# Second layer: level flag gathered across partitions through TensorE and PSUM, with the SP and GpSimd schedules rearranged around it

A Trainium2 kernel in raw Bass, reviewed for correctness before it was run.

## The reference

~~~python
import numpy as np
import jax
import jax.numpy as jnp
def _softmax(x, axis=-1):
    return jax.nn.softmax(x, axis=axis)
def _gelu(x):
    return jax.nn.gelu(x, approximate=True)
def _silu(x):
    return jax.nn.silu(x)
def _sigmoid(x):
    return jax.nn.sigmoid(x)
def _layernorm(x, axis=-1, eps=1e-5):
    m = jnp.mean(x, axis=axis, keepdims=True)
    v = jnp.var(x, axis=axis, keepdims=True)
    return (x - m) / jnp.sqrt(v + eps)
def _scatter_add(tgt, idx, src, axis=0):
    return tgt.at[idx].add(src)
def _segment_sum(src, seg, n):
    return jax.ops.segment_sum(src, seg, n)
kernel_name = 'mk_adj_resnorm_d2_adj_256_79423f'
def setup_inputs(seed: int = 0):
    np.random.seed(seed)
    _w = jnp.asarray
    def _rec_inputs():
        import jax
        import jax.numpy as jnp
        _gk = jax.random.key(seed)
        x = -0.000929 + 1 * jax.random.normal(jax.random.fold_in(_gk, 1), (4096, 256), jnp.float32)
        _a = jax.random.bernoulli(jax.random.fold_in(_gk, 2), 0.00390625, (4096, 4096))
        _a = jnp.logical_or(_a, jnp.eye(4096, dtype=bool))
        _af = _a.astype(jnp.float32)
        adj = _af
        return x, adj
    x, adj = _rec_inputs()
    def _L0_gnn_setup():
        import jax, jax.numpy as jnp
        import numpy as np
        N, F_IN, F_OUT, H = (4096, 256, 64, 4)
        ALPHA = -0.2
        key = jax.random.key(seed)
        ks = jax.random.split(key, 7)
        inputs = jax.random.normal(ks[0], (N, F_IN), dtype=jnp.float32)
        adj = jax.random.bernoulli(ks[1], 0.015, (N, N)).astype(jnp.float32)
        adj = jnp.maximum(adj, jnp.eye(N, dtype=jnp.float32))
        xav = lambda k, shape, gain: jax.random.uniform(k, shape, jnp.float32, -1.0, 1.0) * (gain * np.sqrt(6.0 / (shape[0] + shape[1])))
        W = xav(ks[2], (F_IN, F_OUT * H), 1.414)
        a = xav(ks[3], (2 * F_OUT, H), 1.414)
        bias = jax.random.normal(ks[4], (1, F_OUT * H), dtype=jnp.float32) * 0.02
        res_w = xav(ks[5], (F_IN, F_OUT * H), 1.0)
        res_b = jax.random.normal(ks[6], (F_OUT * H,), dtype=jnp.float32) * 0.02
        return {'inputs': inputs, 'adj': adj, 'W': W, 'a': a, 'bias': bias, 'res_w': res_w, 'res_b': res_b}
    _L0_gnn_all = _L0_gnn_setup()
    _L0_gnn_in = {k: v for k, v in _L0_gnn_all.items() if k in ('W', 'a', 'bias', 'res_w', 'res_b', )}
    del _L0_gnn_all
    def _L1_gnn_setup():
        import jax, jax.numpy as jnp
        import numpy as np
        D_IN = 256
        D_ATTN = 64
        STEPS = 2
        TOP_P = 0.9
        TAU = 1.0
        LN_EPS = 1e-05
        N_NODES = 8192
        def _top_p_attention(X, W1, W2, W3):
            q = X @ W1.T @ W2.T
            k = X @ W3.T
            logits = q @ k.T / TAU
            probs = jax.nn.softmax(logits, axis=-1)
            idx = jnp.argsort(-probs, axis=-1)
            sp = jnp.take_along_axis(probs, idx, axis=-1)
            cs = jnp.cumsum(sp, axis=-1)
            keep_sorted = cs - sp < TOP_P
            rows = jnp.arange(probs.shape[0])[:, None]
            mask = jnp.zeros(probs.shape, dtype=bool).at[rows, idx].set(keep_sorted)
            A = probs * mask
            return A / jnp.maximum(A.sum(-1, keepdims=True), 1e-12)
        key = jax.random.key(seed)
        ks = jax.random.split(key, 8)
        N, d, da, steps = (N_NODES, D_IN, D_ATTN, STEPS)
        X = jax.random.normal(ks[0], (N, d), dtype=jnp.float32)
        S = jax.random.uniform(ks[1], (N, N), dtype=jnp.float32)
        W1 = jax.random.normal(ks[2], (da, d), dtype=jnp.float32) / np.sqrt(d)
        W2 = jax.random.normal(ks[3], (da, da), dtype=jnp.float32) / np.sqrt(da)
        W3 = jax.random.normal(ks[4], (da, d), dtype=jnp.float32) / np.sqrt(d)
        U1 = jax.random.normal(ks[5], (steps, d, d), dtype=jnp.float32) / np.sqrt(d)
        U2 = jax.random.normal(ks[6], (steps, d, d), dtype=jnp.float32) / np.sqrt(d)
        ln_g = jnp.ones((d,), dtype=jnp.float32)
        ln_b = jnp.zeros((d,), dtype=jnp.float32)
        return {'X': X, 'S': S, 'W1': W1, 'W2': W2, 'W3': W3, 'U1': U1, 'U2': U2, 'ln_g': ln_g, 'ln_b': ln_b}
    _L1_gnn_all = _L1_gnn_setup()
    _L1_gnn_in = {k: v for k, v in _L1_gnn_all.items() if k in ('W1', 'W2', 'W3', 'U1', 'U2', 'ln_g', 'ln_b', )}
    del _L1_gnn_all
    return {
        "x": x,
        "adj": adj,
        "L0_gnn_W": _L0_gnn_in["W"],
        "L0_gnn_a": _L0_gnn_in["a"],
        "L0_gnn_bias": _L0_gnn_in["bias"],
        "L0_gnn_res_w": _L0_gnn_in["res_w"],
        "L0_gnn_res_b": _L0_gnn_in["res_b"],
        "L1_gnn_W1": _L1_gnn_in["W1"],
        "L1_gnn_W2": _L1_gnn_in["W2"],
        "L1_gnn_W3": _L1_gnn_in["W3"],
        "L1_gnn_U1": _L1_gnn_in["U1"],
        "L1_gnn_U2": _L1_gnn_in["U2"],
        "L1_gnn_ln_g": _L1_gnn_in["ln_g"],
        "L1_gnn_ln_b": _L1_gnn_in["ln_b"],
    }
def reference(x, adj, L0_gnn_W, L0_gnn_a, L0_gnn_bias, L0_gnn_res_w, L0_gnn_res_b, L1_gnn_W1, L1_gnn_W2, L1_gnn_W3, L1_gnn_U1, L1_gnn_U2, L1_gnn_ln_g, L1_gnn_ln_b):
    import jax
    import jax.numpy as jnp
    def _L0_gnn_ref(inputs, adj, W, a, bias, res_w, res_b):
        import jax, jax.numpy as jnp
        import numpy as np
        N, F_IN, F_OUT, H = (4096, 256, 64, 4)
        ALPHA = -0.2
        h = inputs @ W
        hr = h.reshape(N, F_OUT, H)
        s_src = jnp.einsum('nfh,fh->nh', hr, a[:F_OUT])
        s_dst = jnp.einsum('nfh,fh->nh', hr, a[F_OUT:])
        e = s_src[:, None, :] + s_dst[None, :, :]
        e = jnp.where(e >= 0, e, ALPHA * e)
        att = jax.nn.softmax(e * adj[:, :, None], axis=1)
        out = jnp.einsum('ijh,jfh->ihf', att, hr)
        out = out.reshape(N, H * F_OUT)
        out = out + bias
        out = out + inputs @ res_w + res_b
        return out
    def _L1_gnn_ref(X, S, W1, W2, W3, U1, U2, ln_g, ln_b):
        import jax, jax.numpy as jnp
        import numpy as np
        D_IN = 256
        D_ATTN = 64
        STEPS = 2
        TOP_P = 0.9
        TAU = 1.0
        LN_EPS = 1e-05
        N_NODES = 8192
        def _top_p_attention(X, W1, W2, W3):
            q = X @ W1.T @ W2.T
            k = X @ W3.T
            logits = q @ k.T / TAU
            probs = jax.nn.softmax(logits, axis=-1)
            idx = jnp.argsort(-probs, axis=-1)
            sp = jnp.take_along_axis(probs, idx, axis=-1)
            cs = jnp.cumsum(sp, axis=-1)
            keep_sorted = cs - sp < TOP_P
            rows = jnp.arange(probs.shape[0])[:, None]
            mask = jnp.zeros(probs.shape, dtype=bool).at[rows, idx].set(keep_sorted)
            A = probs * mask
            return A / jnp.maximum(A.sum(-1, keepdims=True), 1e-12)
        N = X.shape[0]
        R = S + jnp.eye(N, dtype=X.dtype)
        R = R / R.sum(-1, keepdims=True)
        Z = jnp.zeros_like(X)
        Xf = X
        Xa = X
        for n in range(STEPS):
            A = _top_p_attention(Xa, W1, W2, W3)
            Xf = R @ Xf
            Xa = A @ Xa
            Z = Z + Xf @ U1[n].T + Xa @ U2[n].T
        h = X + Z
        mu = h.mean(-1, keepdims=True)
        var = jnp.mean((h - mu) ** 2, axis=-1, keepdims=True)
        return (h - mu) / jnp.sqrt(var + LN_EPS) * ln_g + ln_b
    x = _layernorm(x + _L0_gnn_ref(x, adj, L0_gnn_W, L0_gnn_a, L0_gnn_bias, L0_gnn_res_w, L0_gnn_res_b), axis=-1)
    x = _layernorm(x + _L1_gnn_ref(x, adj, L1_gnn_W1, L1_gnn_W2, L1_gnn_W3, L1_gnn_U1, L1_gnn_U2, L1_gnn_ln_g, L1_gnn_ln_b), axis=-1)
    return x
_drawn_inputs = setup_inputs
def setup_inputs(seed=0):
    import zlib
    import numpy as np
    out = dict(_drawn_inputs(seed))
    spreads = {'L1_gnn_ln_g': (1.0, 0.2), 'L1_gnn_ln_b': (0.0, 0.1)}
    factors = {}
    for name, (base, spread) in spreads.items():
        noise = np.random.default_rng([zlib.crc32(name.encode()), seed]).standard_normal(out[name].shape)
        drawn = base * np.exp(spread * noise) if base else spread * noise
        out[name] = jnp.asarray(drawn.astype(out[name].dtype))
    for name, factor in factors.items():
        out[name] = (out[name] * factor).astype(out[name].dtype)
    return out
~~~

## The kernel before

This version passed the check below.

Parts that the change does not touch are left out, as marked.

~~~python
from contextlib import ExitStack
import numpy as np
import concourse.bass as bass
from concourse import mybir
F32 = mybir.dt.float32
F32R = mybir.dt.float32r
ALU = mybir.AluOpType
ACT = mybir.ActivationFunctionType
AX = mybir.AxisListType
I32 = mybir.dt.int32
RMAX = bass.bass_isa.ReduceOp.max
TOP_P = 0.9
SLOPE = -0.2
EPS = 1e-5
H = 4
NCHUNK = (32, 16)
NSORT = (64, 48)
GEO = (0, 6)
ACT_LEVELS = 3
BISECT = 42
def gat_topp_kernel(nc, xT, x, adj, adjTb, Wp, WT, aT, res_w, bias, res_b, ident, sel,
                    W1, W2T, W3T, U1T, U2T, ln_g, ln_b, out):
    N = adj.shape[0]
    NT = N // 128
    TBK = min(8, NT)
    NCH = NT // TBK
    CW = TBK * 128
    NL = N // 512
    NU = NT * H
    NC8 = NCHUNK[0] * 8
    NS = NSORT[0]
    LV = GEO[1]
    UB = 3
    PTR = 5
    LSP = 3 * N // 8
    ATR = 4
    AJR = 3
    XA = 257
    NQ = N // 512
    HT = NT // 2
    CT = 4
    RLEAD = 0
    fslot = {max(HT + m - RLEAD + 1, 2 * m + 4): m for m in range(HT)}
    LAST = max(fslot)
    def pairs_in(n):
        if n < 0:
            return [0]
        if n == 0:
            return list(range(1, RLEAD + 1))
        return [n + RLEAD] if n + RLEAD < NT else []
    ctx = ExitStack()
    with ctx:
        class Region:
            def __init__(self, base, at=0):
                self.base = base
                self.at = at
            def take(self, *shape):
                n = int(np.prod(shape))
# ... lines 59 to 66 left out
        ps = ctx.enter_context(nc.psum_tensor("ps", [128, 4096], F32))
        def bank(b, n=1):
            return ps[:, 512 * b:512 * (b + n)]
        def sem(name):
            return ctx.enter_context(nc.semaphore(name))
        CST = 288
        cb = ctx.enter_context(nc.sbuf_tensor("cb", [128, CST], F32))
        with nc.sbuf_tensor("b0", [128, 52700], F32) as b0:
            pass
        with nc.sbuf_tensor("pad", [128, 41500], F32), nc.sbuf_tensor("hr", [128, N + 512], F32R) as hr:
            pass
        kr = ctx.enter_context(nc.sbuf_tensor("kr", [128, N // 2 + 256], F32))
        b1 = ctx.enter_context(nc.sbuf_tensor("b1", [128, 50600], F32))
# ... lines 80 to 107 left out
        WA = p0.take(2, 264)
        RW = p0.take(2, 256)
        WTs = p0.take(4, 256)
        aTs = p0.take(8)
        WD = p0.take(2, 40)
# ... lines 113 to 119 left out
        KT = kr[:, 0:N // 2]
# ... lines 121 to 125 left out
        V = r1.take(max(N, 2048))[:, 0:N]
# ... lines 127 to 137 left out
        tst = r1.take(2)
        cand = r1.take(2, NC8)
        cand2 = r1.take(NC8)
        srt = r1.take(NS)
        csum = r1.take(NS)
        notk = r1.take(NS)
        vv = r1.take(NS)
        onesr = r1.take(NS)
        m8 = r1.take(2, 8)
        sm = r1.take(20)
        am = r1.take(16)
        at_t = r1.take(2)
        iota = r1.take(16)
        lev = r1.take(5)
        levr = r1.take(5)
        levi = r1.take(1).bitcast(I32)
        w8 = r1.take(3, 8)
        zE = r1.take(3)
        prs = r1.take(2, XA)
        pos = r1.take(XA)
        pq = r1.take(2, 4)
        xan = r1.take(2, 256)
        xz = r1.take(4, 128)
        pzs = r1.take(256)
        hin = r1.take(256)
        hh = r1.take(256)
        gxs = hin
        yr = r1.take(2, 256)
        gxi = r1.take(2, 256)
        u1 = b1[:, r1.at:r1.at + 1024].rearrange("p (a b) -> p a b", a=2)
        w1s = b1[:, r1.at + 1024:r1.at + 1280]
# ... lines 169 to 177 left out
        y0_d = nc.dram_tensor("y0_d", [N, 256], F32).ap()
        X_d = nc.dram_tensor("X_d", [N, 256], F32).ap()
        gx_d = nc.dram_tensor("gx_d", [N, 256], F32).ap()
        y_d = nc.dram_tensor("y_d", [N, 256], F32).ap()
        z_d = nc.dram_tensor("z_d", [N, 256], F32).ap()
        xa_d = nc.dram_tensor("xa_d", [N, 256], F32).ap()
        h_d = nc.dram_tensor("h_d", [N, 256], F32).ap()
# ... lines 185 to 258 left out
        def _(sp):
# ... lines 260 to 318 left out
            for n in range(NT + 3):
                if n >= 1 and n + 1 < NT:
                    sp.wait_ge(g["gx"], n + 2)
                    ld(tile_of(gx_d, n + 1), gxs, g["gd"])
# ... lines 323 to 329 left out
            for i in range(2):
                sp.wait_ge(g["xd"][i], 16 * HT)
            sp.wait_ge(g["nz"], 16 * NT)
            barrier(sp, kS[0])
            g = st[1]
            chunked(xa, xa_d)
            ld(u2, U2T[1].rearrange("(k p) n -> p k n", p=128), s_l1)
            def adjchunk(q):
                if q >= 2 * NT * NCH:
                    return
                if q >= AJR:
                    sp.wait_ge(g["R"], q - AJR + 1)
                t, c = divmod(q, NCH)
                ld(aj[:, q % AJR], adjTb[t % NT][:, c * CW:(c + 1) * CW], g["aj"][q % AJR])
            def gxload(p):
                if p < HT:
                    for i in range(2):
                        ld(gxi[:, i, :], tile_of(gx_d, 2 * p + i), g["gi"])
            def adjpairs(n):
                for p in pairs_in(n):
                    for q in range(2 * p * NCH, 2 * (p + 1) * NCH):
                        adjchunk(q + AJR)
            gxload(0)
            adjpairs(-1)
            for n in range(LAST + 4):
                for p in pairs_in(n - 1):
                    for i in range(2):
                        r = 2 * p + i
                        sp.wait_ge(g["yd"], r + 1)
                        ld(tile_of(y_d if r < NT else z_d, r % NT), yr[:, i, :], g["ys"])
                    gxload(p + 1)
                if 3 <= n < NT + 3:
                    sp.wait_ge(g["acc"], n - 2)
                    ld(tile_of(h_d, n - 3), hh, g["nz"])
                if 2 <= n < NT + 2:
                    ld(hin, tile_of(h_d, n - 2), g["hi"])
                if n - 3 in fslot:
                    m = fslot[n - 3]
                    for i in range(2):
                        sp.wait_ge(g["fo"], 2 * m + i + 1)
                        ld(tile_of(out, 2 * m + i), fin[:, (2 * m + i) % 6, :], g["fd"])
                if n in fslot:
                    m = fslot[n]
                    if m >= 3:
                        sp.wait_ge(g["fd"], 32 * (m - 2))
                    if m >= 1:
                        sp.wait_ge(g["fa"], 2 * m)
                    if m >= 2:
                        sp.wait_ge(g["f1"], 2 * (m - 1))
                    sp.wait_ge(g["nz"], 16 * (2 * m + 2))
                    sp.wait_ge(g["ys"], 16 * (NT + 2 * m + 2))
                    for i in range(2):
                        r = 2 * m + i
                        ld(fin[:, r % 6, :], tile_of(h_d, r), g["fi"])
                        ld(finz[:, i, :], tile_of(z_d, r), g["fi"])
                        ld(finx[:, r % 4, :], tile_of(X_d, r), g["fi"])
                if HT in pairs_in(n):
                    sp.wait_ge(g["ys"], 16 * NT)
                    sp.wait_ge(g["R"], NT * NCH)
                    chunked(xf, y_d)
                adjpairs(n)
            sp.wait_ge(g["fd"], 16 * NT)
            barrier(sp, kS[1])
        @block.gpsimd
        def _(po):
            nc.gpsimd.memset(ones, 1.0)
            nc.gpsimd.memset(mone, -1.0)
            nc.gpsimd.memset(ahalf, 0.5)
            nc.gpsimd.memset(mhalf, -0.5).then_inc(s_ms, 1)
            barrier(po, kA)
            for tt in range(NT):
                po.wait_ge(s_ve, tt + 1)
                nc.gpsimd.tensor_tensor(rstd[:, 0:1], veps[:, 0:1], mhalf, ALU.pow).then_inc(s_rs, 1)
            barrier(po, kB)
            for k in range(LV):
                e = 2.0 ** -min(k + 2, LV)
                nc.gpsimd.memset(exps[:, 0, k:k + 1], e)
                nc.gpsimd.memset(exps[:, 1, k:k + 1], -e if k < LV - 1 else 0.0)
            for i in range(16):
                last = nc.gpsimd.memset(iota[:, i:i + 1], float(i))
# ... lines 410 to 418 left out
            for s in range(2):
                g = st[s]
                def levels(n):
                    po.wait_ge(g["lv"], n + 1)
                    nc.gpsimd.partition_all_reduce(levr, lev, 128, RMAX).then_inc(g["lr"], 1)
                def bracket(t):
                    a = lambda i: ptm[:, i:i + 1]
                    Z = zsum(s, t)
# ... lines 427 to 459 left out
                def accumulate(t):
# ... lines 461 to 463 left out
                    if s == 1:
                        po.wait_ge(g["hi"], 16 * (t + 1))
                    tt(hh, pzs, xa[:, t, 0:256] if s == 0 else hin, ALU.add).then_inc(g["acc"], 1)
                def r_post(p):
                    for i in range(2):
# ... lines 469 to 480 left out
                def norm(r, dst, sem_):
# ... lines 482 to 485 left out
                    return ts(dst, fin[:, r % 6, :], a[:, 8:9], a[:, 9:10], ALU.mult, ALU.add)
                def final_add(m):
                    po.wait_ge(g["fi"], 16 * 6 * (m + 1))
                    for i in range(2):
                        f = fin[:, (2 * m + i) % 6, :]
                        tt(f, f, finz[:, i, :], ALU.add).then_inc(g["fa"], 1)
                def final_first(m):
                    for r in (2 * m, 2 * m + 1):
                        f = fin[:, r % 6, :]
                        plink(norm(r, f, g["s1"]))
                        plink(tt(f, f, gb[:, 0, :], ALU.mult))
                        plink(tt(f, f, gb[:, 1, :], ALU.add))
                        tt(f, f, finx[:, r % 4, :], ALU.add).then_inc(g["f1"], 1)
                def final_second(m):
                    for r in (2 * m, 2 * m + 1):
                        norm(r, fin[:, r % 6, :], g["s2"]).then_inc(g["fo"], 1)
                if s == 1:
                    bracket(0)
                    bracket(1)
                for n in range(LAST + 3 if s else NT + 2):
                    if s == 0 and n < NT:
                        levels(n)
                    if s == 1:
                        for p in pairs_in(n - 1):
                            r_post(p)
                    if 1 <= n <= NT:
                        scale_a(n - 1)
                    if 2 <= n <= NT + 1:
                        accumulate(n - 2)
                    if s == 1:
                        if n - 2 in fslot:
                            final_second(fslot[n - 2])
                        if n - 1 in fslot:
                            final_first(fslot[n - 1])
                        if n < NT:
                            levels(n)
                        if n in fslot:
                            final_add(fslot[n])
                        if n + 2 < NT:
                            bracket(n + 2)
                barrier(po, kS[s])
        @block.tensor
        def _(pe):
            mm = nc.tensor.matmul
            pe.wait_ge(s_c, 16 * 8)
            for h in range(4):
                for k in range(2):
                    o = bank(0)[:, k * 8 + 2 * h:k * 8 + 2 * h + 2]
                    last = mm(o, WTs[0:64, h, k * 128:(k + 1) * 128], aTs[0:64, 2 * h:2 * h + 2], start=True, stop=True)
            last.then_inc(s_wa, 1)
            pe.wait_ge(s_wab, 1)
            pe.wait_ge(s_x0, 16)
            for c in range(NL):
                if c >= 2:
                    pe.wait_ge(s_lo, c - 1)
                for k in range(2):
                    last = mm(bank(1 + c % 2)[0:40, :], WD[:, k, :], xT_s[:, k, c * 512:(c + 1) * 512],
                              start=(k == 0), stop=(k == 1))
                last.then_inc(s_sr, 1)
            pe.wait_ge(s_lo, NL)
            pe.wait_ge(s_sel, 1)
            for i in range(2 * NL):
                h, c = divmod(i, NL // 2)
                if i >= 2:
                    pe.wait_ge(s_sdc, i - 1)
                for d in range(2):
                    last = mm(bank(1 + 2 * (i % 2) + d), selR[0:40, h * 128:(h + 1) * 128],
                              hr[0:40, (2 * c + d) * 512:(2 * c + d + 1) * 512], start=True, stop=True)
                last.then_inc(s_sd, 1)
            pe.wait_ge(s_sdc, 2 * NL)
            for t in range(NT):
                if t >= 2:
# ... lines 558 to 621 left out
            for s in range(2):
                g = st[s]
                lc = [0]
                rc = [0]
                def lslot():
                    i = lc[0]
                    lc[0] += 1
                    if i >= 3:
                        pe.wait_ge(g["el"], i - 2)
                    return bank(2 * (i % 3), 2)
                def rslot():
# ... lines 633 to 677 left out
                def logits(t):
                    pe.wait_ge(g["qd"], t + 1)
                    for c in range(NL // 2):
                        b = lslot()
                        w = slice(c * 512, (c + 1) * 512)
                        for d in range(2):
                            p = slice(64 * d, 64 * d + 64)
                            last = mm(b[:, 512 * d:512 * d + 512], qT[p, t % 2, :], KT[p, w], start=True, stop=True)
                        last.then_inc(g["pl"], 1)
                def zx(tz, tx):
                    if tz is not None:
                        pe.wait_ge(g["xs"], tz + 1)
                    b = lslot()
                    for k in range(2):
# ... lines 692 to 694 left out
                        if tx is not None:
                            last = nc.tensor.transpose(b[:, (2 + k) * 128:(3 + k) * 128],
                                                       xa[:, tx, k * 128:(k + 1) * 128], ident_s)
                    last.then_inc(g["pl"], 1)
                    return lc[0]
                def mq(tz, tx, at_):
                    pe.wait_ge(g["el"], at_)
                    b = lslot()
                    for k in range(2):
                        if tz is not None:
                            last = mm(b[:, 0:256], xz[:, k, :], u2[:, k, :], start=(k == 0), stop=(k == 1))
                    for k in range(2):
                        if tx is not None:
                            last = mm(b[:, 256:384], Mq[:, k, :], xz[:, 2 + k, :],
                                      start=(k == 0), stop=(k == 1))
                    last.then_inc(g["pl"], 1)
                def gx(tx):
                    b = lslot()
                    for k in range(2):
                        last = mm(b[:, 0:512], xz[:, 2 + k, :], u1[:, k, :], start=(k == 0), stop=(k == 1))
                    last.then_inc(g["pl"], 1)
                tat = {}
                def Tr(t):
                    pe.wait_ge(g["mask"], t + 1)
                    for c in range(NCH):
                        o = lslot()
                        tat[t * NCH + c] = lc[0]
                        for b in range(TBK):
                            j = c * TBK + b
                            last = nc.tensor.transpose(o[:, b * 128:(b + 1) * 128],
                                                       scores(s, t)[:, j * 128:(j + 1) * 128], ident_s)
                        last.then_inc(g["pl"], 1)
                def AV(t):
                    o = rslot()
                    for c in range(NCH):
                        q = t * NCH + c
                        pe.wait_ge(g["el"], tat[q])
                        for b in range(TBK):
                            j = c * TBK + b
                            last = mm(o[:, 0:XA], at[:, q % ATR, b, :], xa[:, j, :],
                                      start=(j == 0), stop=(j == NT - 1))
                        last.then_inc(g["av"], 1)
                for t in range(2):
                    mq(None, t, zx(None, t))
                    if s == 0:
                        gx(t)
                logits(0)
                if s == 1:
                    pe.wait_ge(s_l1, 16 * 10)
                    mq(None, 2, zx(None, 2))
                    logits(1)
                    Rmul(1)
                for n in range(NT + 2):
                    tz = n - 2 if n >= 2 else None
                    tx = n + 2 + s if n + 2 + s < NT else None
                    if 1 <= n <= NT:
                        Tr(n - 1)
                    if n + 1 + s < NT:
                        logits(n + 1 + s)
                    zm = tz is not None or tx is not None
                    if zm:
                        a = zx(tz, tx)
                    if 1 <= n <= NT:
                        AV(n - 1)
                    if zm:
                        mq(tz, tx, a)
                    if s == 0 and tx is not None:
                        gx(tx)
                    if s == 1:
                        for p in pairs_in(n):
                            Rmul(2 * p)
                            Rmul(2 * p + 1)
                barrier(pe, kS[s])
        @block.scalar
        def _(ac):
            act = nc.scalar.activation
            ac.wait_ge(s_c, 16 * 8)
            act(selR[0:40, :], selF[0:40, :], ACT.Copy).then_inc(s_sel, 1)
            for c in range(NL):
                ac.wait_ge(s_sr, c + 1)
                act(hr[0:40, c * 512:(c + 1) * 512], bank(1 + c % 2)[0:40, :], ACT.Copy).then_inc(s_hi, 1)
            for i in range(2 * NL):
                h, c = divmod(i, NL // 2)
                ac.wait_ge(s_sd, i + 1)
                act(sd_s[:, h, c * 1024:(c + 1) * 1024], bank(1 + 2 * (i % 2), 2), ACT.Copy).then_inc(s_sdc, 1)
            for t in range(NT):
                ac.wait_ge(s_pm, t + 1)
                act(h_s[:, t, :], bank(3 + t % 2)[:, 0:256], ACT.Copy).then_inc(s_hc, 1)
                act(ssc[:, t, :], bank(3 + t % 2)[:, 256:264], ACT.Copy).then_inc(s_hc, 1)
            barrier(ac, kA)
            def linear(u):
                t, h = divmod(u, 4)
                if u >= UB:
                    ac.wait_ge(s_t, (u - UB + 1) * NCH)
                act(ub[:, u % UB, LSP:N], sd_s[:, h, LSP:N], ACT.Identity,
                    bias=ssc[:, t, 2 * h:2 * h + 1]).then_inc(s_e, 1)
# ... lines 791 to 800 left out
            def out_turned(t):
                ac.wait_ge(s_pv, (4 * t + 4) * NCH)
                if t >= 1:
                    ac.wait_ge(s_of, t)
                act(ots, bank(6 + t % 2), ACT.Copy).then_inc(s_ot, 1)
            linear(0)
            linear(1)
# ... lines 808 to 827 left out
            for s in range(2):
                g = st[s]
                def kev(q):
                    ac.wait_ge(g["km"], q + 1)
                    d, c = divmod(q, NQ // 2)
                    p = slice(64 * d, 64 * d + 64)
                    act(KT[p, c * 512:(c + 1) * 512], bank(2 + q % 2)[p, :], ACT.Copy).then_inc(g["kk"], 1)
                for q in range(NQ):
                    ac.wait_ge(g["kt"], q + 1)
                    if q >= 2:
                        ac.wait_ge(g["km"], q - 1)
                    for k in range(2):
                        act(xt4[:, q % 2, k, :], bank(4 * (q % 2) + k), ACT.Copy).then_inc(g["kc"], 1)
                    if q >= 1:
                        kev(q - 1)
# ... lines 843 to 845 left out
                def slot():
                    i = lc[0]
                    lc[0] += 1
                    ac.wait_ge(g["pl"], i + 1)
                    return bank(2 * (i % 3), 2)
                def logit_ev(t):
                    e2 = scores(s, t).rearrange("p (d n) -> p d n", d=2)
                    for c in range(NL // 2):
                        act(e2[:, :, c * 512:(c + 1) * 512], slot().rearrange("p (d n) -> p d n", d=2),
                            ACT.Copy).then_inc(g["el"], 1)
                def zx_ev(tz, tx):
                    b = slot()
                    lo = 0 if tz is not None else 256
                    hi = 512 if tx is not None else 256
                    act(xz.rearrange("p a b -> p (a b)")[:, lo:hi], b[:, lo:hi], ACT.Copy).then_inc(g["el"], 1)
                def mq_ev(tz, tx):
                    b = slot()
                    if tz is not None:
# ... lines 864 to 870 left out
                    ac.sem_inc(g["el"], 1)
                def gx_ev(tx):
                    b = slot()
                    act(xf[:, tx, 0:256], b[:, 0:256], ACT.Copy)
                    if tx >= 1:
                        ac.wait_ge(g["gd"], 16 * tx)
                    alink(act(gxs, b[:, 256:512], ACT.Copy))
                    ac.sem_inc(g["gx"], 1)
# ... lines 879 to 919 left out
                def av_ev(t):
                    ac.wait_ge(g["av"], (t + 1) * NCH)
                    if t >= 1:
                        ac.wait_ge(g["xs"], t)
                    alink(act(pos, ring()[:, 0:XA], ACT.Copy))
                    ac.sem_inc(g["po"], 1)
                    ac.sem_inc(g["rv"], 1)
                def r_ev(r):
                    ac.wait_ge(g["R"], (r + 1) * NCH)
                    if r >= 2:
                        ac.wait_ge(g["yd"], r - 1)
                    alink(act(prs[:, r % 2, :], ring()[:, 0:XA], ACT.Copy))
                    ac.sem_inc(g["rd"], 1)
                    ac.sem_inc(g["rv"], 1)
                if s == 1:
                    r_ev(0)
                for t in range(2):
                    zx_ev(None, t)
                    mq_ev(None, t)
                    if s == 0:
                        gx_ev(t)
                def acts(t, items, n):
                    items = list(items)
                    for k in range(1, ACT_LEVELS + 1):
                        if t < NT:
                            level(t, k)
                        if k == 2:
                            if 1 <= n <= NT:
                                av_ev(n - 1)
                            if n >= 2 or n + 3 < NT:
                                mq_ev(n - 2 if n >= 2 else None, n + 3 if n + 3 < NT else None)
                    for r in items[:1]:
                        r_ev(r)
                    if n + 2 < NT:
                        expo(n + 2)
                    for r in items[1:]:
                        r_ev(r)
                logit_ev(0)
                expo(0)
                if s == 1:
                    zx_ev(None, 2)
                    mq_ev(None, 2)
                    logit_ev(1)
                    expo(1)
                    r_ev(1)
                for n in range(NT + 2):
                    tz = n - 2 if n >= 2 else None
                    tx = n + 2 + s if n + 2 + s < NT else None
                    if 1 <= n <= NT:
                        for c in range(NCH):
                            q = (n - 1) * NCH + c
                            if q >= ATR:
                                ac.wait_ge(g["av"], q - ATR + 1)
                            act(at[:, q % ATR].rearrange("p a b -> p (a b)"), slot()[:, 0:CW],
                                ACT.Copy).then_inc(g["el"], 1)
                    if n + 1 + s < NT:
                        logit_ev(n + 1 + s)
                    zm = tz is not None or tx is not None
                    if zm:
                        zx_ev(tz, tx)
# ... lines 980 to 992 left out
        def _(ve):
# ... lines 994 to 1001 left out
            ve.wait_ge(s_c, 16 * 8)
            v.tensor_tensor(ident2, ident_s[:, 0:64], ident_s[:, 64:128], ALU.add).then_inc(s_i2, 1)
            ve.wait_ge(s_wa, 1)
            link(v.tensor_copy(WA[:, :, 256:264], bank(0)[:, 0:16].rearrange("p (k n) -> p k n", k=2)))
# ... lines 1006 to 1016 left out
            for t in range(NT):
                ve.wait_ge(s_pm, t + 1)
                ve.wait_ge(s_xi[t % 4], 16 * (t // 4 + 1))
                if t >= 4:
                    ve.wait_ge(s_y0[t % 4], 16 * (t // 4))
                v.tensor_tensor(yo[:, t % 4, :], bank(5 + t % 2)[:, 0:256], xi[:, t % 4, :], ALU.add).then_inc(s_yo, 1)
                ve.wait_ge(s_yo, 2 * t + 1)
                v.tensor_tensor(yo[:, t % 4, :], yo[:, t % 4, :], bb[:, 0, :], ALU.add).then_inc(s_yo, 1)
# ... lines 1025 to 1045 left out
            def masked(u):
                t, h = divmod(u, 4)
                b = ub[:, u % UB, :]
                if u >= UB:
                    ve.wait_ge(s_t, (u - UB + 1) * NCH)
                link(v.tensor_scalar(b[:, 0:LSP], sd_s[:, h, 0:LSP], ssc[:, t, 2 * h:2 * h + 1], None, ALU.add))
                ve.wait_ge(s_e, u + 1)
# ... lines 1053 to 1077 left out
            for s in range(2):
# ... lines 1079 to 1081 left out
                def rmax(t):
                    ve.wait_ge(g["el"], eat[t])
                    link(v.max(m8[:, t % 2, :], scores(s, t)))
                    v.tensor_scalar(sm[:, t % 2:t % 2 + 1], m8[:, t % 2, 0:1], -1.0, None,
                                    ALU.mult).then_inc(g["mx"], 1)
                def cmax(t):
                    E = scores(s, t)
                    CK = N // NCHUNK[0]
                    for c in range(NL // 2):
                        ve.wait_ge(g["el"], eat[t] - NL // 2 + 1 + c)
                        for lo_ in (c * 512, N // 2 + c * 512):
                            for k in range(lo_ // CK, (lo_ + 512) // CK):
# ... lines 1094 to 1115 left out
                def search(t):
                    E = scores(s, t)
                    VN = V[:, 0:N]
                    Z = zsum(s, t)
                    r = GEO[s]
                    if r:
# ... lines 1122 to 1142 left out
                        CK = N // NCHUNK[s]
# ... lines 1144 to 1156 left out
                def threshold(t):
                    nso = NSORT[s]
                    cs = cand[:, t % 2 if s == 0 else 0, 0:8 * NCHUNK[s]]
                    if s == 0:
                        ve.wait_ge(g["xp"], t + 1)
                        v.tensor_scalar(theta, zsum(s, t), TOP_P, None, ALU.mult)
                        v.memset(ghi, 0.0)
                    link(v.tensor_reduce(c8, cs.rearrange("p (c e) -> p c e", e=8)[:, :, 7], AX.X, ALU.max))
                    link(v.tensor_tensor_scan(csum[:, 0:nso], onesr[:, 0:nso], srt[:, 0:nso], ghi, ALU.mult, ALU.add))
                    link(v.scalar_tensor_tensor(out=notk[:, 0:nso], in0=srt[:, 0:nso], scalar=theta, in1=csum[:, 0:nso], op0=ALU.add,
                                                op1=ALU.is_le))
                    v.tensor_scalar(lev[:, 1:2], notk[:, nso - 1:nso], -2.0, 2.0, ALU.mult, ALU.add)
                    v.tensor_scalar(lev[:, 4:5], notk[:, 0:1], 2.0, None, ALU.mult)
                    link(v.scalar_tensor_tensor(out=vv[:, 0:nso], in0=notk[:, 0:nso], scalar=2.0, in1=srt[:, 0:nso], op0=ALU.mult, op1=ALU.max))
                    link(v.tensor_reduce(t_, vv[:, 0:nso], AX.X, ALU.min))
                    v.tensor_scalar(lev[:, 0:1], c8, t_, 2.0, ALU.is_ge, ALU.mult)
                    v.tensor_scalar(csum[:, 0:nso], srt[:, 0:nso], t_, 0.0, ALU.is_equal, ALU.add, accum_out=nt_)
                    link(v.tensor_scalar(notk[:, 0:nso], vv[:, 0:nso], t_, 0.0, ALU.is_equal, ALU.add, accum_out=r_))
                    if s == 1:
                        link(v.scalar_tensor_tensor(out=r_, in0=nt_, scalar=r_, in1=r_, op0=ALU.is_gt, op1=ALU.mult))
                        v.tensor_scalar(cut, r_, 0.0, 2.0 ** -24, ALU.is_gt, ALU.mult)
                    h8 = 4 * NCHUNK[s]
                    link(v.tensor_scalar(csum[:, 0:h8] if h8 <= nso else cand2[:, 0:h8], cs[:, 0:h8], t_, 0.0, ALU.is_equal, ALU.add,
                                         accum_out=rl))
                    if s == 1:
                        v.scalar_tensor_tensor(out=cut, in0=cut, scalar=1.0 - 2.0 ** -24, in1=t_, op0=ALU.add,
                                               op1=ALU.mult)
                    link(v.tensor_scalar(rl, rl, r_, None, ALU.min))
                    link(v.tensor_scalar(rr, rl, -1.0, r_, ALU.mult, ALU.add))
                    link(v.tensor_scalar(part, rl, rr, None, ALU.max))
                    v.tensor_scalar(lev[:, 2:3], part, 16.5, 2.0, ALU.is_ge, ALU.mult)
                    if s == 0:
                        v.tensor_scalar(lev[:, 3:4], nt_, r_, None, ALU.is_gt).then_inc(g["lv"], 1)
                    else:
                        v.tensor_scalar(lev[:, 3:4], part, 8.5, None, ALU.is_ge).then_inc(g["lv"], 1)
                def mark(sync, t, j):
                    io = iota[:, 8 * j:8 * j + 8]
                    v.tensor_scalar(w8[:, 0, :], io, rl, t_, ALU.is_lt, ALU.mult)
                    sync(v.tensor_scalar(w8[:, 1, :], io, rr, t_, ALU.is_lt, ALU.mult))
                    src = scores(s, t) if j == 0 else V
                    HN = N // 2
                    v.match_replace(out=V[:, 0:HN], in_to_replace=w8[:, 0, :], in_values=src[:, 0:HN], imm_value=2.0)
                    sync(v.match_replace(out=V[:, HN:N], in_to_replace=w8[:, 1, :], in_values=src[:, HN:N],
                                         imm_value=2.0))
                def exact(E):
                    VN = V[:, 0:N]
                    def G_of(x, o):
                        inner(v.scalar_tensor_tensor(out=VN, in0=E, scalar=x, in1=E, op0=ALU.is_gt,
                                                     op1=ALU.mult, accum_out=o))
                    inner(v.memset(lo, 0.0))
# ... lines 1207 to 1220 left out
                    inner(v.tensor_tensor(x_, ghi, t_, ALU.subtract))
                    inner(v.tensor_scalar(VN, E, t_, None, ALU.is_equal))
                    inner(v.tensor_tensor_scan(VN, VN, VN, 0.0, ALU.add, ALU.max))
                    inner(v.tensor_scalar(VN, VN, t_, x_, ALU.mult, ALU.add))
                    inner(v.tensor_scalar(VN, VN, theta, None, ALU.is_lt))
                    inner(v.scalar_tensor_tensor(out=VN, in0=E, scalar=t_, in1=VN, op0=ALU.is_ge, op1=ALU.mult))
                    inner(v.scalar_tensor_tensor(out=VN, in0=E, scalar=t_, in1=VN, op0=ALU.is_gt, op1=ALU.max))
                    inner(v.tensor_scalar(VN, VN, 2.0, None, ALU.mult))
                def finish(t):
                    E = scores(s, t)
                    VN = V[:, 0:N]
                    if s == 1:
                        mark(link, t, 0)
                        if t + 2 < NT:
                            rmax(t + 2)
                    ve.wait_ge(g["lr"], t + 1)
                    link(v.tensor_reduce(levi[0:1, :], levr[0:1, :], AX.X, ALU.max))
                    level = ve.value_load(levi[0:1, :], min_val=0, max_val=2)
                    with ve.If(level >= 1):
                        if s == 0:
                            mark(inner, t, 0)
                        mark(inner, t, 1)
                        with ve.If(level >= 2):
                            exact(E)
                        if s == 0:
                            inner(v.scalar_tensor_tensor(out=E, in0=VN, scalar=t_, in1=E, op0=ALU.is_gt,
                                                         op1=ALU.mult))
                    v.scalar_tensor_tensor(out=E, in0=VN if s else E, scalar=cut if s else t_, in1=E,
                                           op0=ALU.is_gt if s else ALU.is_ge, op1=ALU.mult).then_inc(g["mask"], 1)
                eat = {}
                el_at = 2 * (2 if s else 3) + NL // 2
                eat[0] = el_at
                if s == 1:
                    el_at += 2 + NL // 2
                    eat[1] = el_at
                for n in range(NT - 1 - s):
                    el_at += NL // 2 + (NCH if n >= 1 else 0)
                    eat[n + 1 + s] = el_at
                    tx = n + 2 + s < NT
                    el_at += 2 if (n >= 2 or tx) else 0
                    el_at += 1 if (s == 0 and tx) else 0
                if s == 0:
                    cmax(0)
                else:
                    rmax(0)
                for n in range(LAST + 3 if s else NT):
                    if n < NT:
                        search(n)
                    else:
                        final_stats(n)
                    if n < NT:
                        threshold(n)
                        if s == 0 and n + 1 < NT:
                            cmax(n + 1)
                        finish(n)
                barrier(ve, kS[s])
def kernel(**inputs):
# ... lines 1278 to 1280 left out
    N = a["adj"].shape[0]
# ... lines 1282 to 1306 left out
    args = {k: nc.dram_tensor("in_" + k, v.shape, F32, kind="ExternalInput").ap() for k, v in arrays.items()}
    out = nc.dram_tensor("out_0", [N, 256], F32, kind="ExternalOutput").ap()
# ... lines 1309 to 1312 left out
~~~

## The change

In stage `s == 1` the slow `partition_all_reduce` of the exactness flags leaves GpSimd. VectorE folds the five flags of each partition into `lev1`, TensorE multiplies that column by the identity into one row of a logits-ring slot, and VectorE takes the maximum straight from PSUM. GpSimd now does its final-normalisation work before `scale_a` and `accumulate`. SP splits the adjacency prefetch into halves around the `y`/`z` stores, with most of the final slots one trip later to match.

~~~diff
--- before.py
+++ after.py
@@ -39,9 +39,9 @@
     NQ = N // 512
     HT = NT // 2
     CT = 4
     RLEAD = 0
-    fslot = {max(HT + m - RLEAD + 1, 2 * m + 4): m for m in range(HT)}
+    fslot = {max(HT + m - RLEAD + 2, 2 * m + 4): m for m in range(HT)}
     LAST = max(fslot)
     def pairs_in(n):
         if n < 0:
             return [0]
@@ -149,8 +149,9 @@
         at_t = r1.take(2)
         iota = r1.take(16)
         lev = r1.take(5)
         levr = r1.take(5)
+        lev1 = r1.take(1)
         levi = r1.take(1).bitcast(I32)
         w8 = r1.take(3, 8)
         zE = r1.take(3)
         prs = r1.take(2, XA)
@@ -344,21 +345,23 @@
             def gxload(p):
                 if p < HT:
                     for i in range(2):
                         ld(gxi[:, i, :], tile_of(gx_d, 2 * p + i), g["gi"])
-            def adjpairs(n):
+            def adjpairs(n, half):
                 for p in pairs_in(n):
-                    for q in range(2 * p * NCH, 2 * (p + 1) * NCH):
+                    for q in range((2 * p + half) * NCH, (2 * p + half + 1) * NCH):
                         adjchunk(q + AJR)
-            gxload(0)
-            adjpairs(-1)
-            for n in range(LAST + 4):
-                for p in pairs_in(n - 1):
+            def rstore(n):
+                for p in pairs_in(n):
                     for i in range(2):
                         r = 2 * p + i
                         sp.wait_ge(g["yd"], r + 1)
                         ld(tile_of(y_d if r < NT else z_d, r % NT), yr[:, i, :], g["ys"])
                     gxload(p + 1)
+            gxload(0)
+            adjpairs(-1, 0)
+            adjpairs(-1, 1)
+            for n in range(LAST + 4):
                 if 3 <= n < NT + 3:
                     sp.wait_ge(g["acc"], n - 2)
                     ld(tile_of(h_d, n - 3), hh, g["nz"])
                 if 2 <= n < NT + 2:
@@ -383,12 +386,16 @@
                         ld(fin[:, r % 6, :], tile_of(h_d, r), g["fi"])
                         ld(finz[:, i, :], tile_of(z_d, r), g["fi"])
                         ld(finx[:, r % 4, :], tile_of(X_d, r), g["fi"])
                 if HT in pairs_in(n):
+                    rstore(n - 1)
                     sp.wait_ge(g["ys"], 16 * NT)
                     sp.wait_ge(g["R"], NT * NCH)
                     chunked(xf, y_d)
-                adjpairs(n)
+                adjpairs(n, 0)
+                if HT not in pairs_in(n):
+                    rstore(n - 1)
+                adjpairs(n, 1)
             sp.wait_ge(g["fd"], 16 * NT)
             barrier(sp, kS[1])
         @block.gpsimd
         def _(po):
@@ -507,23 +514,20 @@
                         levels(n)
                     if s == 1:
                         for p in pairs_in(n - 1):
                             r_post(p)
+                        if n - 2 in fslot:
+                            final_second(fslot[n - 2])
+                        if n - 1 in fslot:
+                            final_first(fslot[n - 1])
+                        if n in fslot:
+                            final_add(fslot[n])
                     if 1 <= n <= NT:
                         scale_a(n - 1)
                     if 2 <= n <= NT + 1:
                         accumulate(n - 2)
-                    if s == 1:
-                        if n - 2 in fslot:
-                            final_second(fslot[n - 2])
-                        if n - 1 in fslot:
-                            final_first(fslot[n - 1])
-                        if n < NT:
-                            levels(n)
-                        if n in fslot:
-                            final_add(fslot[n])
-                        if n + 2 < NT:
-                            bracket(n + 2)
+                    if s == 1 and n + 2 < NT:
+                        bracket(n + 2)
                 barrier(po, kS[s])
         @block.tensor
         def _(pe):
             mm = nc.tensor.matmul
@@ -733,8 +737,11 @@
                             j = c * TBK + b
                             last = mm(o[:, 0:XA], at[:, q % ATR, b, :], xa[:, j, :],
                                       start=(j == 0), stop=(j == NT - 1))
                         last.then_inc(g["av"], 1)
+                def gather_level(t):
+                    pe.wait_ge(g["lv"], t + 1)
+                    mm(lslot()[0:1, 0:128], lev1, ident_s, start=True, stop=True).then_inc(g["pl"], 1)
                 for t in range(2):
                     mq(None, t, zx(None, t))
                     if s == 0:
                         gx(t)
@@ -760,10 +767,13 @@
                         mq(tz, tx, a)
                     if s == 0 and tx is not None:
                         gx(tx)
                     if s == 1:
+                        if n == 0:
+                            gather_level(0)
                         for p in pairs_in(n):
                             Rmul(2 * p)
+                            gather_level(n)
                             Rmul(2 * p + 1)
                 barrier(pe, kS[s])
         @block.scalar
         def _(ac):
@@ -947,8 +957,11 @@
                             if 1 <= n <= NT:
                                 av_ev(n - 1)
                             if n >= 2 or n + 3 < NT:
                                 mq_ev(n - 2 if n >= 2 else None, n + 3 if n + 3 < NT else None)
+                    if n < NT:
+                        lc[0] += 1
+                        ac.sem_inc(g["el"], 1)
                     for r in items[:1]:
                         r_ev(r)
                     if n + 2 < NT:
                         expo(n + 2)
@@ -1187,9 +1200,10 @@
                     v.tensor_scalar(lev[:, 2:3], part, 16.5, 2.0, ALU.is_ge, ALU.mult)
                     if s == 0:
                         v.tensor_scalar(lev[:, 3:4], nt_, r_, None, ALU.is_gt).then_inc(g["lv"], 1)
                     else:
-                        v.tensor_scalar(lev[:, 3:4], part, 8.5, None, ALU.is_ge).then_inc(g["lv"], 1)
+                        link(v.tensor_scalar(lev[:, 3:4], part, 8.5, None, ALU.is_ge))
+                        v.tensor_reduce(lev1, lev, AX.X, ALU.max).then_inc(g["lv"], 1)
                 def mark(sync, t, j):
                     io = iota[:, 8 * j:8 * j + 8]
                     v.tensor_scalar(w8[:, 0, :], io, rl, t_, ALU.is_lt, ALU.mult)
                     sync(v.tensor_scalar(w8[:, 1, :], io, rr, t_, ALU.is_lt, ALU.mult))
@@ -1232,10 +1246,15 @@
                     if s == 1:
                         mark(link, t, 0)
                         if t + 2 < NT:
                             rmax(t + 2)
-                    ve.wait_ge(g["lr"], t + 1)
-                    link(v.tensor_reduce(levi[0:1, :], levr[0:1, :], AX.X, ALU.max))
+                    if s == 0:
+                        ve.wait_ge(g["lr"], t + 1)
+                        flags = levr[0:1, :]
+                    else:
+                        ve.wait_ge(g["pl"], levat[t])
+                        flags = bank(2 * ((levat[t] - 1) % 3))[0:1, 0:128]
+                    link(v.tensor_reduce(levi[0:1, :], flags, AX.X, ALU.max))
                     level = ve.value_load(levi[0:1, :], min_val=0, max_val=2)
                     with ve.If(level >= 1):
                         if s == 0:
                             mark(inner, t, 0)
@@ -1252,14 +1271,18 @@
                 eat[0] = el_at
                 if s == 1:
                     el_at += 2 + NL // 2
                     eat[1] = el_at
-                for n in range(NT - 1 - s):
-                    el_at += NL // 2 + (NCH if n >= 1 else 0)
-                    eat[n + 1 + s] = el_at
+                levat = {}
+                for n in range(NT):
+                    el_at += NCH if n >= 1 else 0
+                    if n + 1 + s < NT:
+                        el_at += NL // 2
+                        eat[n + 1 + s] = el_at
                     tx = n + 2 + s < NT
                     el_at += 2 if (n >= 2 or tx) else 0
-                    el_at += 1 if (s == 0 and tx) else 0
+                    el_at += 1 if (s == 1 or tx) else 0
+                    levat[n] = el_at
                 if s == 0:
                     cmax(0)
                 else:
                     rmax(0)
~~~

## The check

The check is the build for the chip, then a run in the instruction-level simulator with its race detector on. The run must end, and the outputs must be finite and agree with the reference within bounds. The ways it can end:

A. it passes
B. a data race: two accesses to the same memory (SBUF, PSUM or DRAM) that nothing orders, a PSUM bank conflict among them
C. a semaphore race: a wait that different increments can meet, or an increment or clear that is not ordered with a wait and can change what the wait sees
D. deadlock or hang: instructions wait on each other for ever, whether the build finds the cycle, the simulator stops, or the run times out
E. NaN or inf turns up in an output or on the way
F. wrong values: finite, but they differ from the reference by more than the check allows
G. a read of memory that was never written or still holds another tile's data, or an access out of bounds
H. the build refuses the kernel: no space, an operand or instruction that the hardware rules do not allow, or a check of the builder such as low-precision accumulation
I. the chip stops the program with an error

## The review, before the run

Sizes: NT=32, NCH=4, NL=8, HT=16, `lslot` ring of three two-bank slots.

**Early release of the gather slot (least trust).** ACT runs `lc[0] += 1; ac.sem_inc(g["el"], 1)` without waiting for `pl` or for VectorE's read. So `el` can call the slot free before it is read, or even written.
- If the gather is slot i, the same bank returns at slot i+3, the third chunk of `Tr(n)`.
- No `lslot()` call lies between `gather_level(n)` and `Tr(n)`; only `Rmul(2n+1)` does, and it uses the other ring.
- `Tr(n)` opens with `pe.wait_ge(g["mask"], t + 1)`. VectorE signals `mask` after its linked read of the bank. Reuse is ordered.
- The gather's own write waits `el >= i-2`, so slot i-3 is evicted.
- The preceding `el` increment is `mq_ev`'s, which runs for every n<32, so increments stay in order.

**Slot counts.**
- Before the loop PE uses 4 (zx/mq) + 4 (logits 0) + 2 + 4 = 14, equal to `eat[1]`.
- Trip 0 adds 4 + 2 + 1, so `levat[0]` = 21; PE's gather is index 20. The bank formula `(levat-1)%3` matches.
- Trips 1 to 29 add 4+4+2+1; trips 30 and 31 add 4+2+1. PE, ACT and `levat` agree.
- Gathers: one explicit at n=0 because `pairs_in(0)` is empty, then one for each n=1..31, making 32. ACT skips 32 under `n < NT`.
- The `s == 0` counts are unchanged.

**`lev1`.** All five `lev` columns are written and the last is linked before the reduce. PE waits `lv >= t+1`. The next overwrite follows `pl >= levat[t]`. Flags 0, 1 and 2 times identity are exact in fp32. The row read, `[0:1, 0:128]`, is exactly what was written.

**Lost `lv` wait on GpSimd.** `levels(n)` used to hold `bracket(n+2)` behind `threshold(n)`. `bracket(n+2)` needs `expo(n+2)`, which needs the maximum from `rmax(n+2)` inside `finish(n)`, after `threshold(n)`. ACT's `level(n, k)` also precedes that `expo`. The order survives, assuming the elided `bracket` and `expo` waits are the expected ones.

**Deadlock.**
- `finish(n)` now needs `Rmul(2n)`, hence chunk 8n+3 from SP's `adjpairs(n, 0)`. SP's `acc`, `fo`, `fa` and `f1` waits earlier in trip n need only GpSimd trip n-1.
- `Rmul(2n+1)` needs chunk 8n+7, issued after `rstore(n-1)`. That needs `r_post(n-1)`, first in GpSimd trip n.
- Old `levels(n)` sat between `final_first` and `final_add`, so VectorE's final statistics in trip n can only need `fa` from trip n-1. Moving finals ahead of `scale_a(n-1)` closes no cycle, because PE and ACT in trip n need only `scale_a(n-2)`.
- At n=16, `rstore(15)` is pulled before the `ys` wait, so the 32 stores it needs are issued. It is not repeated afterwards.

**Final slots.**
- `fslot` gives 18..32 and 34, all distinct.
- Pair HT+m is stored at trip 17+m, after that trip's loads, so slot 18+m or a later one is needed, and 18+m is used for m = 0..14. The wait `16 * (NT + 2m + 2)` equals the stores issued: 62 for m=14, 64 for m=15.
- The store of m-3 precedes the load of m in the same trip, so the six `fin` rows suffice.
- Tile 2m+1 of `h_d` is stored by trip 2m+4.

**Other checks.**
- `hh`, `hin`, `gxi` and `yr` keep their handshakes.
- DVE reads banks 0–5 while `Rmul` and `r_ev` use the other ring, so no PSUM collision appears.
- The same-engine order of the GpSimd final operations is unchanged.
- `r1` grows by one word; SBUF totals 53192 words, within about 53248. Whether `b1`'s 50600 had a spare word is not visible, but an exact fit is unlikely.
- An fp32 matmul with one stationary column and the int32 output of a max reduce look legal.

Chances: A 82%, B 5%, C 2%, D 5%, E 0.5%, F 2%, G 1%, H 2%, I 0.5%.
Forecast: A.

## The result

The version failed with a semaphore race.

~~~text
SemaphoreRace: SP (I-1600) waits for semaphore $233 fd_1 >= 416, which can be met by SP (I-1588) (incremented it to 400), SP (I-1590) (incremented it to 416) and also by SP (I-1594) (incremented it to 432), SP (I-1596) (incremented it to 448): on hardware the wait may pass after either.
~~~

On a Trainium2 chip this version had given the right result.

## Why

**The numbers.** N is 4096, so NT = 32 and HT = 16. The changed line `fslot = {max(HT + m - RLEAD + 2, 2 * m + 4): m for m in range(HT)}` puts pairs m = 0..14 at slots 18..32 and m = 15 at slot 34. Slot 33 is empty.

On SP, a trip n first stores the pair of slot n-3, and each pair adds 32 to `fd`. It then loads the pair of slot n, behind `sp.wait_ge(g["fd"], 32 * (m - 2))`. That wait means "pairs 0..m-3 have left `fin`".

- Slots 21 to 32 (m = 3..14): slot n-3 is m-3. Issued so far is 32·(m-2), exactly the value waited for.
- Trip 33: slot 30 is m = 12. Its stores bring the issued total to 400 and 416. No load follows.
- Trip 34: slot 31 is m = 13. Its stores bring the issued total to 432 and 448. The load of m = 15 then waits for 32·13 = 416.

So SP asks for 416 with 448 issued. These are the four increments and the wait value of the message. Nothing in trip 34 proves that the m = 12 stores landed before the m = 13 stores were issued. The only DMA that SP issues between them is the `hh` store, whose `nz` wait on SP comes after the `fd` wait. Increments of either pair can therefore make up the count.

**Why the earlier version passed.** It also had slack in program order. Its slots were 17..30, 32 and 34.
- Trip 32 waited for 384 with 416 issued.
- Trip 34 waited for 416 with 448 issued.

A likely difference is that other waits there vouched for the older pair.
- Trip 32: m = 11 was stored in trip 31, before the last `aj` loads. The `yd` waits at the top of trip 32 depend on those loads.
- Trip 34: m = 12 was stored in trip 32, before the m = 14 loads. `final_add(14)` waits for those loads on GpSimd before `accumulate(31)`, and SP waits for `acc` of that.

If the checker takes DMAs of one queue to finish in order, or finds the older increments already landed, both old waits were settled before they were reached. The new slots put the m = 12 stores after the m = 14 loads, and that evidence is gone. The rule the checker applies is not shown, so this contrast is an inference.

**Repair.** None is shown. The smallest one waits for every store issued so far (not run):

`sp.wait_ge(g["fd"], 32 * sum(k + 3 <= n for k in fslot))`

It stays under `if m >= 3`. It gives the old values for m = 3..14 and 448 for m = 15. All counted stores have been issued earlier on SP, so it adds no cycle. It should cure this wait, because only all increments issued so far together meet it, so pair 12 has landed. Its cost is waiting for the m = 13 stores as well.

**Unconnected lines.** By this arithmetic `lev1`, `gather_level`, `levat`, ACT's early `el` increment and the split `adjpairs` play no part. `rstore` does nothing in trips 33 and 34. Whether anything else would be reported after this message is not settled.

## On a chip

The version gave the right result on a chip. By the Trainium skill's page "DMA: Bandwidth & Descriptors", a DMA's 16 increments come from engines that finish independently, so 416 could be reached while one engine still lags on pair 12, and the load of pair 15 reuses the same `fin` rows (24 % 6 = 30 % 6 = 0). If store and load run on the same rings, which the omitted body of `ld` would show, the start order within each ring makes an overwrite unlikely, so the wait is weak in principle and no harm has been seen.

## The review in hindsight

The step that went wrong is: "The store of m-3 precedes the load of m in the same trip, so the six `fin` rows suffice." It holds for m = 3..14 only. The review had itself written that `fslot` gives "18..32 and 34", and that gap breaks the pattern. At trip 34 the store in the same trip is m = 13, while m = 12 went out in trip 33.

The review checked that the row was free in program order and assumed that the `fd` threshold then named the right stores. It worked `ys` out with numbers ("62 for m=14, 64 for m=15") but never set `32 * (m - 2)` against the `fd` total issued. For m = 15 that is 416 against 448, visible from the changed line and the two `if` blocks on SP.

Much of the effort went to the new PSUM gather and its slot counts, and nothing the run shows contradicts that part. C was given 2%.

## What to carry to other kernels

When a schedule table changes, recount every cumulative DMA wait, above all at each irregular slot: list the increments issued before the wait and compare their total with the threshold. A threshold below the issued total can be met by the wrong DMA, unless something else proves that the older ones have landed. A passing earlier version may have leaned on such indirect proof, and moving a store by one trip can take it away. Wait for everything issued, or give each buffer in flight its own semaphore.
